# Reordering of the vector engine's work between attention output and FFN, and of the matmul order in the second FFN product

A Trainium2 kernel in raw Bass, reviewed for correctness before it was run.

## The reference

~~~python
import numpy as np
import jax
import jax.numpy as jnp
def _softmax(x, axis=-1):
    return jax.nn.softmax(x, axis=axis)
def _gelu(x):
    return jax.nn.gelu(x, approximate=True)
def _silu(x):
    return jax.nn.silu(x)
def _sigmoid(x):
    return jax.nn.sigmoid(x)
def _layernorm(x, axis=-1, eps=1e-05):
    m = jnp.mean(x, axis=axis, keepdims=True)
    v = jnp.var(x, axis=axis, keepdims=True)
    return (x - m) / jnp.sqrt(v + eps)
def _scatter_add(tgt, idx, src, axis=0):
    return tgt.at[idx].add(src)
def _segment_sum(src, seg, n):
    return jax.ops.segment_sum(src, seg, n)
kernel_name = 'mk_xattn_ffn_d1_seqx_r4_5a5a89'
def setup_inputs(seed: int=0):
    np.random.seed(seed)
    _w = jnp.asarray
    def _rec_inputs():
        import jax
        import jax.numpy as jnp
        _rk = jax.random.key(seed)
        x = -0.0002928 + 1 * jax.random.normal(jax.random.fold_in(_rk, 1), (4, 512, 256), jnp.float32)
        _lenS = 512 - jax.random.randint(jax.random.fold_in(_rk, 7), (4,), 0, max(1, 512 // 4) + 1, jnp.int32)
        _lenS2 = 512 - jax.random.randint(jax.random.fold_in(_rk, 8), (4,), 0, max(1, 512 // 4) + 1, jnp.int32)
        _ctx_1024P = jax.random.normal(jax.random.fold_in(_rk, 11), (4, 16, 256), jnp.float32)
        _ctx_1024c = jax.random.dirichlet(jax.random.fold_in(_rk, 511), 0.3 * jnp.ones((16,), jnp.float32), (4, 512))
        _ctx_1024t = jnp.einsum('bsk,bkd->bsd', _ctx_1024c, _ctx_1024P)
        _ctx_1024t = _ctx_1024t * jax.lax.rsqrt(jnp.mean(jnp.square(_ctx_1024t)) + 1e-12) * 0.953939
        ctx_1024 = -1.39393e-06 + 0.999914 * (_ctx_1024t + 0.3 * jax.random.normal(jax.random.fold_in(_rk, 611), (4, 512, 256), jnp.float32))
        return (x, ctx_1024)
    x, ctx_1024 = _rec_inputs()
    def _L0_xattn_setup():
        import jax, jax.numpy as jnp
        import numpy as np
        D_MODEL = 256
        N_HEADS = 16
        D_HEAD = D_MODEL // N_HEADS
        WINDOW = 128
        def _heads(x):
            B, S, _ = x.shape
            return x.reshape(B, S, N_HEADS, D_HEAD).transpose(0, 2, 1, 3)
        key = jax.random.key(seed)
        ks = jax.random.split(key, 11)
        B, S = (1, 1024)
        s = 1.0 / np.sqrt(D_MODEL)
        return {'query': jax.random.normal(ks[0], (B, S, D_MODEL), jnp.float32), 'key': jax.random.normal(ks[1], (B, S, D_MODEL), jnp.float32), 'value': jax.random.normal(ks[2], (B, S, D_MODEL), jnp.float32), 'Wq': jax.random.normal(ks[3], (D_MODEL, D_MODEL), jnp.float32) * s, 'bq': jnp.zeros((D_MODEL,), jnp.float32), 'Wk': jax.random.normal(ks[4], (D_MODEL, D_MODEL), jnp.float32) * s, 'bk': jnp.zeros((D_MODEL,), jnp.float32), 'Wv': jax.random.normal(ks[5], (D_MODEL, D_MODEL), jnp.float32) * s, 'bv': jnp.zeros((D_MODEL,), jnp.float32), 'Wo': jax.random.normal(ks[6], (D_MODEL, D_MODEL), jnp.float32) * s, 'bo': jnp.zeros((D_MODEL,), jnp.float32)}
    _L0_xattn_all = _L0_xattn_setup()
    _L0_xattn_in = {k: v for k, v in _L0_xattn_all.items() if k in ('Wq', 'bq', 'Wk', 'bk', 'Wv', 'bv', 'Wo', 'bo')}
    del _L0_xattn_all
    def _L0_ffn_setup():
        import jax, jax.numpy as jnp
        import numpy as np
        def _binarize(w):
            alpha = jax.lax.stop_gradient(jnp.mean(jnp.abs(w), axis=1, keepdims=True))
            bw = alpha * jnp.sign(w)
            return w + jax.lax.stop_gradient(bw - w)
        key = jax.random.key(seed)
        k1, k2, k3, k4, k5 = jax.random.split(key, 5)
        D, H = (256, 1024)
        x = jax.random.normal(k1, (64, 196, D), dtype=jnp.float32)
        w1 = jax.random.normal(k2, (H, D), dtype=jnp.float32) * 0.02
        b1 = jax.random.normal(k3, (H,), dtype=jnp.float32) * 0.02
        w2 = jax.random.normal(k4, (D, H), dtype=jnp.float32) * 0.02
        b2 = jax.random.normal(k5, (D,), dtype=jnp.float32) * 0.02
        return {'x': x, 'w1': w1, 'b1': b1, 'w2': w2, 'b2': b2}
    _L0_ffn_all = _L0_ffn_setup()
    _L0_ffn_in = {k: v for k, v in _L0_ffn_all.items() if k in ('w1', 'b1', 'w2', 'b2')}
    del _L0_ffn_all
    return {'x': x, 'ctx_1024': ctx_1024, 'L0_xattn_Wq': _L0_xattn_in['Wq'], 'L0_xattn_bq': _L0_xattn_in['bq'], 'L0_xattn_Wk': _L0_xattn_in['Wk'], 'L0_xattn_bk': _L0_xattn_in['bk'], 'L0_xattn_Wv': _L0_xattn_in['Wv'], 'L0_xattn_bv': _L0_xattn_in['bv'], 'L0_xattn_Wo': _L0_xattn_in['Wo'], 'L0_xattn_bo': _L0_xattn_in['bo'], 'L0_ffn_w1': _L0_ffn_in['w1'], 'L0_ffn_b1': _L0_ffn_in['b1'], 'L0_ffn_w2': _L0_ffn_in['w2'], 'L0_ffn_b2': _L0_ffn_in['b2']}
def reference(x, ctx_1024, L0_xattn_Wq, L0_xattn_bq, L0_xattn_Wk, L0_xattn_bk, L0_xattn_Wv, L0_xattn_bv, L0_xattn_Wo, L0_xattn_bo, L0_ffn_w1, L0_ffn_b1, L0_ffn_w2, L0_ffn_b2):
    import jax
    import jax.numpy as jnp
    def _L0_xattn_ref(query, key, value, Wq, bq, Wk, bk, Wv, bv, Wo, bo):
        import jax, jax.numpy as jnp
        import numpy as np
        D_MODEL = 256
        N_HEADS = 16
        D_HEAD = D_MODEL // N_HEADS
        WINDOW = 128
        def _heads(x):
            B, S, _ = x.shape
            return x.reshape(B, S, N_HEADS, D_HEAD).transpose(0, 2, 1, 3)
        B, S, _ = query.shape
        q = _heads(query @ Wq.T + bq)
        k = _heads(key @ Wk.T + bk)
        v = _heads(value @ Wv.T + bv)
        scores = jnp.einsum('bhqd,bhkd->bhqk', q, k) / np.sqrt(D_HEAD).astype(np.float32)
        idx = jnp.arange(S)
        local = jnp.abs(idx[:, None] - idx[None, :]) <= WINDOW // 2
        scores = jnp.where(local[None, None, :, :], scores, -jnp.inf)
        attn = jax.nn.softmax(scores, axis=-1)
        ctx = jnp.einsum('bhqk,bhkd->bhqd', attn, v)
        ctx = ctx.transpose(0, 2, 1, 3).reshape(B, S, D_MODEL)
        return ctx @ Wo.T + bo
    def _L0_ffn_ref(x, w1, b1, w2, b2):
        import jax, jax.numpy as jnp
        import numpy as np
        def _binarize(w):
            alpha = jax.lax.stop_gradient(jnp.mean(jnp.abs(w), axis=1, keepdims=True))
            bw = alpha * jnp.sign(w)
            return w + jax.lax.stop_gradient(bw - w)
        bw1 = _binarize(w1)
        h = jnp.einsum('bsd,hd->bsh', x, bw1) + b1
        h = jax.nn.gelu(h, approximate=False)
        bw2 = _binarize(w2)
        out = jnp.einsum('bsh,dh->bsd', h, bw2) + b2
        return out
    x = x + _L0_xattn_ref(_layernorm(x, axis=-1), ctx_1024, ctx_1024, L0_xattn_Wq, L0_xattn_bq, L0_xattn_Wk, L0_xattn_bk, L0_xattn_Wv, L0_xattn_bv, L0_xattn_Wo, L0_xattn_bo)
    x = x + _L0_ffn_ref(_layernorm(x, axis=-1), L0_ffn_w1, L0_ffn_b1, L0_ffn_w2, L0_ffn_b2)
    return x
_drawn_inputs = setup_inputs
def setup_inputs(seed=0):
    import zlib
    import numpy as np
    out = dict(_drawn_inputs(seed))
    spreads = {'L0_xattn_bq': (0.0, 0.377),
     'L0_xattn_bk': (0.0, 0.8),
     'L0_xattn_bv': (0.0, 0.1),
     'L0_xattn_bo': (0.0, 0.1)}
    factors = {'L0_ffn_b1': 8.0, 'L0_ffn_b2': 3.376}
    for name, (base, spread) in spreads.items():
        noise = np.random.default_rng([zlib.crc32(name.encode()), seed]).standard_normal(out[name].shape)
        drawn = base * np.exp(spread * noise) if base else spread * noise
        out[name] = jnp.asarray(drawn.astype(out[name].dtype))
    for name, factor in factors.items():
        out[name] = (out[name] * factor).astype(out[name].dtype)
    return out
~~~

## The kernel before

This version passed the check below.

Parts that the change does not touch are left out, as marked.

~~~python
from contextlib import ExitStack
import concourse.bass as bass
from concourse import mybir
ALU = mybir.AluOpType
ACT = mybir.ActivationFunctionType
AX = mybir.AxisListType
F32 = mybir.dt.float32
F32R = mybir.dt.float32r
BF16 = mybir.dt.bfloat16
P = 128
B, S, D = 4, 512, 256
H, DH = 16, 16
F = 1024
REACH = 64
EPS = 1e-5
BIG = 3.0e38
C = D // P
TT = S // P
FC = F // P
QB = 32
NB = S // QB
WB = 2 * REACH // QB + 1
WIN = WB * QB
UNITS = 4
HU = H // UNITS
PER_BANK = 3
NWIN = UNITS * NB
STEPS = -(-NWIN // PER_BANK)
AHEAD = 3
RING = 6
TPAD = REACH // QB
TJ = NB + 2 * TPAD
SCALE = DH ** -0.5
C_IDENT, C_QUAD, C_HEAD, C_DELTA, C_EDGE = 0, 128, 256, 264, 296
C_END = C_EDGE + 2 * QB
# ... lines 36 to 38 left out
def runs_of(t):
    out = []
    for u, j, slot in windows_of(t):
        if out and out[-1][0] == u:
            out[-1][2] += 1
        else:
            out.append([u, j, 1, slot])
    return out
def finished_blocks(t):
    out = []
    for u, j, n, _ in runs_of(t):
        before = max(0, j - TPAD)
        after = NB if j + n == NB else max(0, j + n - TPAD)
        if after > before:
            out.append((u, before, after))
# ... lines 54 to 63 left out
FILL_AT = {STEPS: ("k", 0), STEPS + 1: ("q", 0), STEPS + 2: ("q", 1)}
HALF = S // 2
def bank_uses(prefetch, attention=True, weights=False):
    next_scores = [(("scores of next", t), t) for t in range(AHEAD)]
    if not attention:
# ... lines 69 to 71 left out
    for t in range(STEPS + AHEAD + 1):
        if AHEAD <= t < STEPS:
            names.append((("scores", t), t % RING))
        for u in range(UNITS):
            if t - AHEAD - 1 == (NB * u) // PER_BANK:
                names.append((("context", u), 6 + u % 2))
        if prefetch and t in T1_AT:
            names.append((("norm1_t", T1_AT.index(t)), (t + 2) % RING))
        if prefetch and t in FILL_AT:
            names.append((FILL_AT[t], t % RING))
    names += [(("k", 1), 1), (("v", 0), 2)] * prefetch + [("alpha1", 3)] * weights
    names += [(("attn_out", i), (4, 5, 3, 0)[i]) for i in range(TT)]
    names += [(("v", 1), 1)] * prefetch + [("alpha2", 5)] * weights
    names += next_scores * prefetch
    names += [(("norm2_t", 0), 3), (("norm2_t", 1), 4)]
    names += [(("hidden", i), (5, 3, 4)[i % 3]) for i in range(FC)]
    return Banks(names + [(("ffn_out", i), 6 + i) for i in range(2)])
DVE_OWN = 60
def xattn_ffn_kernel(nc, x, ctx_t, wq_t, wk_t, wv_t, wo_t, w1_t, w2_t, cols, rows, consts, out):
    START, FIRST = bank_uses(True, attention=False), bank_uses(True, weights=True)
    LOOP, LAST = bank_uses(True), bank_uses(False)
    with ExitStack() as ctx:
        def sb(name, shape, dt=F32):
            return ctx.enter_context(nc.sbuf_tensor(name, shape, dt))
        def sem(name):
            return ctx.enter_context(nc.semaphore(name))
        bank = [ctx.enter_context(nc.psum_tensor(f"bank{i}", [P, 512], F32)) for i in range(8)]
# ... lines 99 to 103 left out
        w1 = raw[:, 0:C * F].rearrange("p (c n) -> p c n", c=C)
        w2 = raw[:, C * F:].rearrange("p (c n) -> p c n", c=FC)
        hid = raw[:, 0:3 * S].rearrange("p (i s) -> p i s", i=3)
        x1_b2 = raw[:, 3 * S:5 * S].rearrange("p (t d) -> p t d", t=TT)
        y = raw[:, 5 * S:7 * S].rearrange("p (t d) -> p t d", t=TT)
        sign1 = sb("sign1", [P, C, F], F32R)
        sign2 = sb("sign2", [P, FC, D], F32R)
        alpha1 = sb("alpha1", [P, FC])
        alpha2 = sb("alpha2", [P, D])
        col = sb("col", [P, 3 * C + FC])
        bo_row = sb("bo_row", [P, D])
        b2_row = sb("b2_row", [P, D])
# ... lines 116 to 146 left out
        attn_t = sb("attn_t", [P, C, S])
        x1 = sb("x1", [P, TT, D])
        stats2 = sb("stats2", [P, TT, 6])
        mv2 = sb("mv2", [P, TT, 2])
        rstd2 = sb("rstd2", [P, TT])
        norm2 = sb("norm2", [P, TT, D])
        n2_hi = sb("n2_hi", [P, C, S], F32R)
        n2_lo = sb("n2_lo", [P, C, S], F32R)
        hid_hi = sb("hid_hi", [P, 3, S], F32R)
        hid_lo = sb("hid_lo", [P, 3, S], F32R)
        const_loaded = sem("const_loaded")
        x_loaded = sem("x_loaded")
# ... lines 159 to 166 left out
        abs_ready = sem("abs_ready")
        filled = [sem(f"filled{i}") for i in range(8)]
        emptied = [sem(f"emptied{i}") for i in range(8)]
        dve_done, pool_done = sem("dve_done"), sem("pool_done")
# ... lines 171 to 176 left out
        x1_b2_ready = sem("x1_b2_ready")
        stats2_ready, rstd2_ready, norm2_ready = sem("stats2_ready"), sem("rstd2_ready"), sem("norm2_ready")
        n2_hi_ready = sem("n2_hi_ready")
        hid_hi_ready, hid_lo_ready = sem("hid_hi_ready"), sem("hid_lo_ready")
        y_ready = sem("y_ready")
        def part(tile_ap, offset, *dims):
            return bass.AP(tile_ap.tensor, tile_ap.offset + offset, [tile_ap.ap[0], *dims])
        def uses_before(plan, b, name):
            if name[0] == "scores" and name[1] < AHEAD:
                name = ("scores of next", name[1])
                if plan is FIRST:
                    plan = START
                else:
                    plan, b, name = of_last_row(plan, b, name)
            i, n = plan.place[name]
            if plan is START:
                return i, n
            if plan is FIRST:
                return i, START.uses[i] + n
            return i, (b - 1) * LOOP.uses[i] + (START.uses[i] + FIRST.uses[i] + n)
        def of_last_row(plan, b, name):
            i, _ = LOOP.place[name]
            assert FIRST.place[name] == LOOP.place[name] and FIRST.uses[i] == LOOP.uses[i]
            return LOOP, b - 1, name
        def wait_filled(eng, plan, b, name):
            i, before = uses_before(plan, b, name)
            eng.wait_ge(filled[i], before + 1)
            return i
        def wait_read(eng, plan, b, name):
            i, before = uses_before(plan, b, name)
            eng.wait_ge(emptied[i], before + 1)
        class Own:
            def __init__(self, eng, done):
                self.eng, self.done, self.base, self.n = eng, done, 0, 0
            def mark(self, ins):
                self.n += 1
                return ins.then_inc(self.done, 1)
            def wait(self):
                self.eng.wait_ge(self.done, self.base + self.n)
# ... lines 216 to 250 left out
        def _(pool):
            own = Own(pool, pool_done)
            def rstd(stats_ready, made, ready, mv, dst, tiles):
                pool.wait_ge(stats_ready, made)
                own.mark(pool.tensor_tensor(dst[:, tiles], mv[:, tiles, 1], eps[:, tiles], ALU.add))
                own.wait()
                pool.tensor_tensor(dst[:, tiles], dst[:, tiles], minus_half[:, tiles],
                                   ALU.pow).then_inc(ready, 1)
            def add_row(dst, src, row, ready):
                pool.tensor_tensor(dst, src, part(row[:, :], 0, [0, TT], [1, D]), ALU.add).then_inc(ready, 1)
            def k_diag_odd(plan, b, m):
                wait_read(pool, plan, b, ("k", m))
                for p in range(HU):
# ... lines 264 to 266 left out
                    if p == 0:
                        i = pool.tensor_tensor(dst, keys, part(mask, 0, [0, NB], [0, QB]), ALU.mult)
                    else:
                        i = pool.tensor_scalar(dst, keys, mask, 1.0, ALU.mult, ALU.mult)
                i.then_inc(k_diag_pool, 1)
# ... lines 272 to 276 left out
            def iteration(plan, b):
                prefetch = plan is not LAST
                if prefetch:
                    rstd(stats1_ready, b + 2, rstd1_ready, mv1, rstd1, slice(0, TT))
                for m in range(C):
                    for half in range(2):
                        add_bv(b, m, half)
                for half in range(2):
                    rstd(stats2_ready, 2 * b + (half + 1), rstd2_ready, mv2, rstd2,
                         slice(TT // 2 * half, TT // 2 * (half + 1)))
                if prefetch:
                    k_diag_odd(plan, b, 0)
                wait_read(pool, plan, b, ("attn_out", TT - 1))
                if plan is FIRST:
                    wait_filled(pool, plan, b, "alpha2")
                add_row(x1_b2, x1[:, :, :], b2_row, x1_b2_ready)
                if prefetch:
                    k_diag_odd(plan, b, 1)
                    add_row(x_bo[:, :, :], x_in[:, :, :], bo_row, x_bo_ready)
# ... lines 296 to 305 left out
            add_row(x_bo[:, :, :], x_in[:, :, :], bo_row, x_bo_ready)
            iteration(FIRST, 0)
            before = own.n
            with pool.Fori(1, B - 1) as b:
# ... lines 310 to 315 left out
        def _(act):
# ... lines 317 to 325 left out
            def exp_step(plan, b, t):
                act.wait_ge(shifted, b * STEPS + (t + 1))
                i, _ = uses_before(plan, b, ("scores", t))
                w = WIN * len(windows_of(t))
                act.activation(probs[:, t % 3, :, :].rearrange("p a b -> p (a b)")[:, 0:w],
                               bank[i][:, 0:w], ACT.Exp, scale=SCALE).then_inc(emptied[i], 1)
            def num_den(plan, b, u, half):
# ... lines 333 to 338 left out
                act.activation(den[r:r + 64, q], bank[i][64 - r:128 - r, q],
                               ACT.Identity).then_inc(emptied[i] if half else half_read, 1)
            def size_of_weights(n):
                if n == 0:
# ... lines 343 to 345 left out
            def iteration(plan, b):
                prefetch = plan is not LAST
                for t in range(STEPS + 2):
                    if t < STEPS:
                        exp_step(plan, b, t)
                    if prefetch and t + AHEAD in FILL_AT:
                        project_bias(plan, b, *FILL_AT[t + AHEAD])
                    for u in range(UNITS):
                        if t == last_step(u) + 2:
                            num_den(plan, b, u, 0)
                            num_den(plan, b, u, 1)
                    if prefetch and t + AHEAD in T1_AT:
                        copy_norm1_t(plan, b, T1_AT.index(t + AHEAD))
                    if plan is FIRST and 12 <= t < 16:
                        size_of_weights(t - 12)
                    if plan is not FIRST and t == 6:
                        act.wait_ge(y_ready, b)
                        act.dma_start(tokens(out, (b - 1) * (S * D)), y[:, :, :]).then_inc(y_free, 16)
                if prefetch:
                    project_bias(plan, b, "k", 1)
                for c in range(C):
                    i = wait_filled(act, plan, b, ("norm2_t", c))
                    act.activation(n2_hi[:, c, :], bank[i][:, :], ACT.Identity).then_inc(n2_hi_ready, 1)
                if plan is FIRST:
                    wait_read(act, plan, b, "alpha1")
                for i in range(FC):
                    k = wait_filled(act, plan, b, ("hidden", i))
                    act.activation(hid[:, i % 3, :], bank[k][:, :], ACT.Gelu, bias=b1[:, i:i + 1],
                                   scale=alpha1[:, i:i + 1]).then_inc(emptied[k], 1)
                    wait_read(act, plan, b, ("hidden", i))
                    act.activation(hid_hi[:, i % 3, :], hid[:, i % 3, :],
                                   ACT.Identity).then_inc(hid_hi_ready, 1)
            act.wait_ge(const_loaded, 32)
            for m in range(C):
# ... lines 380 to 385 left out
            act.sem_inc(y_free, 16)
            iteration(FIRST, 0)
            with act.Fori(1, B - 1) as b:
                iteration(LOOP, b)
# ... lines 390 to 394 left out
        def _(dve):
            own = Own(dve, dve_done)
            def statistics(src, stats, mv, stats_ready, tiles):
                for t in tiles:
                    own.mark(dve.bn_stats(stats[:, t, :], src[:, t, :]))
                own.wait()
                dve.memset(wait_slot[:, :], 0.0)
                for t in tiles:
                    i = dve.bn_aggr(mv[:, t, :], stats[:, t, :])
                i.then_inc(stats_ready, 1)
            def normalize(src, mv, rstd, dst, rstd_ready, made, ready, tiles):
                dve.wait_ge(rstd_ready, made)
                for t in tiles:
                    i = dve.tensor_scalar(dst[:, t, :], src[:, t, :], mv[:, t, 0:1], rstd[:, t:t + 1],
                                          ALU.subtract, ALU.mult)
# ... lines 410 to 433 left out
                i = wait_filled(dve, plan, b, (("scores", "scores of next")[rows_on], t))
                for u, j, n, slot in runs_of(t):
                    own.mark(dve.tensor_reduce(
                        part_max[:, u % 2, j + TPAD:j + TPAD + n, :].rearrange("p a b -> p (a b)"),
                        bank[i][:, WIN * slot:WIN * (slot + n)].rearrange("p (a b) -> p a b", b=QB),
                        AX.X, ALU.max, apply_transpose=True))
                own.wait()
                for u, i0, i1 in finished_blocks(t):
                    first = part_max[:, u % 2, i0, WB - 1:WB]
                    last = own.mark(dve.tensor_reduce(
                        neg_max[:, u % 2, i0:i1],
                        part(first, 0, [WB, i1 - i0], [WB - 1, WB]),
                        AX.X, ALU.max, negate=True))
                own.wait()
                for u, i0, i1 in finished_blocks(t):
                    n = i1 - i0
                    last = dve.tensor_tensor(
                        max_diag[:, u % 2, REACH + QB * i0:REACH + QB * i1].rearrange("p (a b) -> p a b", b=QB),
                        part(delta, 0, [0, n], [1, QB]),
                        part(neg_max[:, u % 2, i0:i1], 0, [1, n], [0, QB]), ALU.mult)
                last.then_inc(max_ready, 1)
            def reciprocal(q):
                own.mark(dve.reciprocal(den[:, q], den[:, q]))
            def divide(m, half):
                own.wait()
                q = slice(HALF * half, HALF * (half + 1))
                dve.tensor_tensor(num[:, m, q], num[:, m, q], den[:, q], ALU.mult).then_inc(ctx_raw_ready, 1)
            def wait_num_den(plan, b, m, half):
                if half:
                    wait_read(dve, plan, b, ("context", 2 * m))
                    wait_read(dve, plan, b, ("context", 2 * m + 1))
                else:
                    dve.wait_ge(half_read, UNITS * b + (2 * m + 2))
            def sign_of_weights(n):
                if n == 0:
                    dve.wait_ge(w12_loaded, 32)
                neg = x1[:, :, :].rearrange("p t d -> p (t d)")
                w = raw[:, TT * D * n:TT * D * (n + 1)]
                sign = (sign1, sign2)[n // 2][:, :, :].rearrange("p a b -> p (a b)")
                if n:
                    dve.wait_ge(signs_ready, n)
                own.mark(dve.tensor_scalar(neg, w, 0.0, None, ALU.is_lt))
                own.wait()
                dve.scalar_tensor_tensor(out=sign[:, TT * D * (n % 2):TT * D * (n % 2 + 1)], in0=w, scalar=0.0,
                                         in1=neg, op0=ALU.is_gt, op1=ALU.subtract).then_inc(signs_ready, 1)
            def mean_size(plan, name, dst, count):
                i = wait_filled(dve, plan, 0, name)
                dve.tensor_scalar(dst[:, :], bank[i][:, 0:dst.shape[1]], 1.0 / count, None,
                                  ALU.mult).then_inc(emptied[i], 1)
            def residual(plan, b, i):
                k = wait_filled(dve, plan, b, ("attn_out", i))
                dve.tensor_tensor(x1[:, i, :], bank[k][:, 0:D], x_bo[:, i, :], ALU.add).then_inc(emptied[k], 1)
            def statistics2(plan, b, half):
                tiles = range(TT // 2 * half, TT // 2 * (half + 1))
                for i in tiles:
                    residual(plan, b, i)
                for i in tiles:
                    wait_read(dve, plan, b, ("attn_out", i))
                statistics(x1, stats2, mv2, stats2_ready, tiles)
            def scale_out(plan, b, i):
                k = wait_filled(dve, *of_last_row(plan, b, ("ffn_out", i)))
                dve.tensor_tensor(norm2[:, 2 * i:2 * i + 2, :], bank[k][:, :].rearrange("p (t d) -> p t d", d=D),
                                  part(alpha2[:, :], 0, [0, 2], [1, D]), ALU.mult).then_inc(emptied[k], 1)
            def finish_row(plan, b):
                for i in range(2):
                    wait_read(dve, *of_last_row(plan, b, ("ffn_out", i)))
                dve.wait_ge(x1_b2_ready, b)
                dve.wait_ge(y_free, 16 * b)
                dve.tensor_tensor(y[:, :, :], norm2[:, :, :], x1_b2[:, :, :], ALU.add).then_inc(y_ready, 1)
            def iteration(plan, b):
                prefetch = plan is not LAST
                recip_at = (last_step(1) + AHEAD + 3, last_step(1) + AHEAD + 5)
                if plan is not FIRST:
                    for i in range(2):
                        scale_out(plan, b, i)
                for t in range(AHEAD, STEPS):
                    step_max(plan, b, t)
                    if plan is not FIRST and t == 4:
                        finish_row(plan, b)
                    if prefetch and t == 5:
                        dve.wait_ge(x_loaded, 16 * b + 32)
                        statistics(x_in, stats1, mv1, stats1_ready, range(TT))
                    if prefetch and t == 7:
                        normalize(x_in, mv1, rstd1, norm1, rstd1_ready, b + 2, norm1_ready, range(TT))
                    if plan is FIRST and 8 <= t < 12:
                        sign_of_weights(t - 8)
                    for half in range(2):
                        for piece in range(2):
                            if t == recip_at[half] + piece:
                                if piece == 0:
                                    wait_num_den(plan, b, 0, half)
                                q0 = HALF * half + HALF // 2 * piece
                                reciprocal(slice(q0, q0 + HALF // 2))
                                if piece == 1:
                                    divide(0, half)
                if prefetch:
                    k_diag_even(plan, b, 0, range(HU))
                for half in range(2):
                    wait_num_den(plan, b, 1, half)
                    reciprocal(slice(HALF * half, HALF * (half + 1)))
                    divide(1, half)
                dve.wait_ge(x_bo_ready, b + 1)
                statistics2(plan, b, 0)
                if prefetch:
                    v_transpose(plan, b, 0)
                if plan is FIRST:
                    mean_size(plan, "alpha1", alpha1, D)
                normalize(x1, mv2, rstd2, norm2, rstd2_ready, 2 * b + 1, norm2_ready, range(TT // 2))
                statistics2(plan, b, 1)
                normalize(x1, mv2, rstd2, norm2, rstd2_ready, 2 * b + 2, norm2_ready, range(TT // 2, TT))
                if prefetch:
                    v_transpose(plan, b, 1)
                for c in range(C):
                    i, _ = uses_before(plan, b, ("norm2_t", c))
                    dve.wait_ge(n2_hi_ready, C * b + (c + 1))
                    dve.tensor_tensor(n2_lo[:, c, :], bank[i][:, :], n2_hi[:, c, :].bitcast(F32),
                                      ALU.subtract).then_inc(emptied[i], 1)
                if plan is FIRST:
                    mean_size(plan, "alpha2", alpha2, F)
                for i in range(FC):
                    if prefetch:
                        heads = range(0, 2) if i in (3, 6) else range(2, HU)
                        if i < AHEAD:
                            step_max(plan, b, i, 1)
                        elif i < 5:
                            v_place(plan, b, 0, heads)
                        elif i == 5:
                            k_diag_even(plan, b, 1, range(HU))
                        else:
                            v_place(plan, b, 1, heads)
                    dve.wait_ge(hid_hi_ready, b * FC + (i + 1))
                    dve.tensor_tensor(hid_lo[:, i % 3, :], hid[:, i % 3, :], hid_hi[:, i % 3, :].bitcast(F32),
                                      ALU.subtract).then_inc(hid_lo_ready, 1)
            dve.memset(part_max[:, :, :, :], -BIG)
            dve.memset(max_diag[:, :, :].bitcast(F32), 0.0)
            dve.memset(q_t[:, :, 0:REACH], 0.0)
            dve.memset(q_t[:, :, REACH + S:], 0.0)
            dve.wait_ge(x_loaded, 16)
            statistics(x_in, stats1, mv1, stats1_ready, range(TT))
            dve.wait_ge(const_loaded, 32)
            dve.tensor_copy(quad_ones[:, :], const[:, C_QUAD:C_QUAD + P])
            dve.tensor_copy(ident16[:, :], ident)
            dve.tensor_copy(edge16[:, :, :].rearrange("p a b -> p (a b)"),
                            const[:, C_EDGE:C_END]).then_inc(tables_ready, 1)
            normalize(x_in, mv1, rstd1, norm1, rstd1_ready, 1, norm1_ready, range(TT))
            for m in range(C):
                k_diag_even(START, 0, m, range(HU))
            dve.wait_ge(zeros_ready, 1)
            for m in range(C):
                for u in (2 * m, 2 * m + 1):
                    dve.tensor_copy(part(v_ones[:, u, 0, 64 * (1 - u % 2):], 0, [P, NB], [DH, HU], [1, DH]),
                                    part(const[:, C_QUAD:], 0, [0, NB], [QB, HU], [0, DH]))
                v_transpose(START, 0, m)
                v_place(START, 0, m, range(HU))
            for t in range(AHEAD):
                step_max(START, -1, t, 1)
            iteration(FIRST, 0)
            before = own.n
            with dve.Fori(1, B - 1) as b:
                own.enter((b - 1) * DVE_OWN + before)
                iteration(LOOP, b)
                assert own.n == DVE_OWN, own.n
            own.enter((B - 2) * DVE_OWN + before)
            iteration(LAST, B - 1)
            for i in range(2):
                scale_out(LAST, B, i)
            finish_row(LAST, B)
        @block.tensor
        def _(pe):
            def take(plan, b, name):
                i, before = uses_before(plan, b, name)
                if not (isinstance(before, int) and before == 0):
                    pe.wait_ge(emptied[i], before)
                return i
            def transpose_norm(plan, b, kind, src, c, tiles=range(TT)):
                i, _ = uses_before(plan, b, (kind, c))
                if 0 in tiles:
                    take(plan, b, (kind, c))
                for t in tiles:
                    ins = pe.transpose(bank[i][:, P * t:P * (t + 1)], src[:, t, P * c:P * (c + 1)], ident)
                if TT - 1 in tiles:
                    ins.then_inc(filled[i], 1)
            def project(plan, b, kind, m):
                w, src = {"q": (wq, norm1_t), "k": (wk, ctx_in), "v": (wv, ctx_in)}[kind]
                i = take(plan, b, (kind, m))
                for c in range(C):
                    ins = pe.matmul(bank[i][:, :], w[:, c, P * m:P * (m + 1)], src[:, c, :],
                                    start=(c == 0), stop=(c == C - 1))
                ins.then_inc(filled[i], 1)
            def scores(plan, b, t, rows_on=0):
                i = take(plan, b, (("scores", "scores of next")[rows_on], t))
                b = b + rows_on
                n = len(windows_of(t))
# ... lines 627 to 629 left out
                for u, j, slot in windows_of(t):
                    if j == 0 and u % 2 == 0:
                        pe.wait_ge(k_diag_dve, C * b + (u // 2 + 1))
                    if j == 0 and u % 2 == 1:
                        pe.wait_ge(k_diag_pool, C * b + (u // 2 + 1))
                    w0 = 1 if j < TPAD else 0
                    w1_ = WB - 1 if j >= NB - TPAD else WB
                    ins = pe.matmul(bank[i][:, WIN * slot + QB * w0:WIN * slot + QB * w1_],
                                    k_diag[:, u, j, :], q_t[:, u // 2, QB * (j + w0):QB * (j + w1_)],
                                    start=False, stop=False, skip_group_check=True)
                ins.then_inc(filled[i], 1)
            def shift(plan, b, t):
                i, _ = uses_before(plan, b, ("scores", t))
                u, j, _ = windows_of(t)[-1]
                last = NB * u + min(j + 2 * TPAD, NB - 1)
                pe.wait_ge(max_ready, b * STEPS + (last // PER_BANK + 1))
                for u, j, n, slot in runs_of(t):
                    ins = pe.matmul(bank[i][:, WIN * slot:WIN * (slot + n)], quad_ones[:, :],
                                    part(max_diag[:, u % 2, QB * j:QB * j + 1], 0, [QB, n], [1, WIN]),
                                    start=False, stop=True, skip_group_check=True)
                ins.then_inc(shifted, 1)
            def context(plan, b, t):
                wait_read(pe, plan, b, ("scores", t))
                for u, j, slot in windows_of(t):
                    if j == 0:
                        take(plan, b, ("context", u))
                        pe.wait_ge(v_ready, C * b + (u // 2 + 1))
                    i, _ = uses_before(plan, b, ("context", u))
                    i0, i1 = max(0, j - TPAD), min(NB, j + TPAD + 1)
                    w0 = i0 - j + TPAD
                    ins = pe.matmul(bank[i][:, QB * i0:QB * i1], v_ones[:, u, j, :],
                                    probs[:, t % 3, slot, QB * w0:QB * (w0 + i1 - i0)],
                                    start=(j == 0), stop=(j == NB - 1), skip_group_check=True)
                    if j == NB - 1:
                        ins.then_inc(filled[i], 1)
            def attention_out(plan, b, i):
                pe.wait_ge(attn_ready, 2 * C * b + (2 * C - 1 + i // (TT // 2)))
                k = take(plan, b, ("attn_out", i))
                for m in range(C):
                    ins = pe.matmul(bank[k][:, 0:D], attn_t[:, m, P * i:P * (i + 1)], wo[:, m, :],
                                    start=(m == 0), stop=(m == C - 1))
                ins.then_inc(filled[k], 1)
            def sums_of_sizes(plan, which):
                k = take(plan, 0, which)
                pe.wait_ge(abs_ready, 2 if which == "alpha1" else 4)
                for i in range(FC):
                    if which == "alpha1":
                        for c in range(C):
                            ins = pe.matmul(bank[k][:, i:i + 1], w1[:, c, P * i:P * (i + 1)], ones[:, 0:1],
                                            start=(c == 0), stop=(c == C - 1))
                    else:
                        ins = pe.matmul(bank[k][:, 0:D], ones[:, :], w2[:, i, :],
                                        start=(i == 0), stop=(i == FC - 1))
                ins.then_inc(filled[k], 1)
            def hidden(plan, b, i):
                k = take(plan, b, ("hidden", i))
                for half in (n2_hi, n2_lo):
                    for c in range(C):
                        if i == 0 and half is n2_hi:
                            pe.wait_ge(n2_hi_ready, C * b + (c + 1))
                        if i == 0 and half is n2_lo:
                            wait_read(pe, plan, b, ("norm2_t", c))
                        ins = pe.matmul(bank[k][:, :], sign1[:, c, P * i:P * (i + 1)], half[:, c, :],
                                        start=(c == 0 and half is n2_hi),
                                        stop=(c == C - 1 and half is n2_lo))
                ins.then_inc(filled[k], 1)
            def ffn_out(plan, b, i):
                pe.wait_ge(hid_hi_ready, b * FC + (i + 1))
                pe.wait_ge(hid_lo_ready, b * FC + (i + 1))
                for t in range(TT):
                    k, _ = uses_before(plan, b, ("ffn_out", t // 2))
                    if i == 0 and t % 2 == 0:
                        take(plan, b, ("ffn_out", t // 2))
                    for half in (hid_hi, hid_lo):
                        ins = pe.matmul(bank[k][:, D * (t % 2):D * (t % 2 + 1)],
                                        half[:, i % 3, P * t:P * (t + 1)], sign2[:, i, :],
                                        start=(i == 0 and t % 2 == 0 and half is hid_hi),
                                        stop=(i == FC - 1 and half is hid_lo), skip_group_check=True)
                    if i == FC - 1 and t % 2:
                        ins.then_inc(filled[k], 1)
            def iteration(plan, b):
                prefetch = plan is not LAST
                for t in range(AHEAD, STEPS + AHEAD + 1):
                    if AHEAD <= t < STEPS:
                        scores(plan, b, t)
                    if t > AHEAD:
                        context(plan, b, t - AHEAD - 1)
                    if AHEAD <= t < STEPS + AHEAD:
                        shift(plan, b, t - AHEAD)
                    if prefetch and t in T1_AT:
                        if t == T1_AT[0]:
                            pe.wait_ge(norm1_ready, b + 2)
                        transpose_norm(plan, b, "norm1_t", norm1, T1_AT.index(t))
                    if prefetch and t in FILL_AT:
                        if t == STEPS:
                            for c in range(C):
                                wait_read(pe, plan, b, ("norm1_t", c))
                            pe.wait_ge(ctx_loaded, 16 * b + 32)
                        project(plan, b, *FILL_AT[t])
                if plan is FIRST:
                    pe.wait_ge(wo_loaded, 16)
                if prefetch:
                    project(plan, b, "k", 1)
                    project(plan, b, "v", 0)
                if plan is FIRST:
                    sums_of_sizes(plan, "alpha1")
                for i in range(TT):
                    attention_out(plan, b, i)
                if prefetch:
                    project(plan, b, "v", 1)
                if plan is FIRST:
                    sums_of_sizes(plan, "alpha2")
                if prefetch:
                    scores(plan, b, 0, 1)
                for half in range(2):
                    if half and prefetch:
                        for t in range(1, AHEAD):
                            scores(plan, b, t, 1)
                    pe.wait_ge(norm2_ready, 2 * b + (half + 1))
                    for c in range(C):
                        transpose_norm(plan, b, "norm2_t", norm2, c,
                                       range(TT // 2 * half, TT // 2 * (half + 1)))
                for i in range(FC + 2):
                    if i < FC:
                        hidden(plan, b, i)
                    if i >= 2:
                        ffn_out(plan, b, i - 2)
            pe.wait_ge(ctx_loaded, 16)
            pe.wait_ge(wk_loaded, 16)
            for m in range(C):
                project(START, 0, "k", m)
            pe.wait_ge(const_loaded, 32)
            pe.wait_ge(norm1_ready, 1)
            for c in range(C):
                transpose_norm(START, 0, "norm1_t", norm1, c)
# ... lines 765 to 776 left out
            for t in range(AHEAD):
                scores(START, -1, t, 1)
            iteration(FIRST, 0)
            with pe.Fori(1, B - 1) as b:
                iteration(LOOP, b)
            iteration(LAST, B - 1)
def kernel(x, ctx_1024, L0_xattn_Wq, L0_xattn_bq, L0_xattn_Wk, L0_xattn_bk, L0_xattn_Wv, L0_xattn_bv,
# ... lines 784 to 813 left out
    args = [nc.dram_tensor(name, a.shape, mybir.dt.from_np(a.dtype), kind="ExternalInput").ap()
            for name, a in arrays.items()]
    out = nc.dram_tensor("y_out", (B, S, D), F32, kind="ExternalOutput").ap()
# ... lines 817 to 820 left out
~~~

## The change

The change shortens the path from the attention output projection to the FFN. On the vector engine all four residual adds are issued early so that their banks come free sooner, and both value transposes move into the gap while the second half's reciprocal root is computed. On the tensor engine `ffn_out` runs all matmuls on the high parts first, so it need wait only for `hid_hi_ready` before starting and for `hid_lo_ready` later. The arithmetic is meant to stay the same.

~~~diff
--- before.py
+++ after.py
@@ -485,10 +485,8 @@
                 dve.tensor_tensor(x1[:, i, :], bank[k][:, 0:D], x_bo[:, i, :], ALU.add).then_inc(emptied[k], 1)
             def statistics2(plan, b, half):
                 tiles = range(TT // 2 * half, TT // 2 * (half + 1))
                 for i in tiles:
-                    residual(plan, b, i)
-                for i in tiles:
                     wait_read(dve, plan, b, ("attn_out", i))
                 statistics(x1, stats2, mv2, stats2_ready, tiles)
             def scale_out(plan, b, i):
                 k = wait_filled(dve, *of_last_row(plan, b, ("ffn_out", i)))
@@ -532,18 +530,22 @@
                     wait_num_den(plan, b, 1, half)
                     reciprocal(slice(HALF * half, HALF * (half + 1)))
                     divide(1, half)
                 dve.wait_ge(x_bo_ready, b + 1)
+                halves = (range(TT // 2), range(TT // 2, TT))
+                for i in halves[0]:
+                    residual(plan, b, i)
                 statistics2(plan, b, 0)
+                for i in halves[1]:
+                    residual(plan, b, i)
+                if plan is FIRST:
+                    mean_size(plan, "alpha1", alpha1, D)
+                normalize(x1, mv2, rstd2, norm2, rstd2_ready, 2 * b + 1, norm2_ready, halves[0])
+                statistics2(plan, b, 1)
                 if prefetch:
                     v_transpose(plan, b, 0)
-                if plan is FIRST:
-                    mean_size(plan, "alpha1", alpha1, D)
-                normalize(x1, mv2, rstd2, norm2, rstd2_ready, 2 * b + 1, norm2_ready, range(TT // 2))
-                statistics2(plan, b, 1)
-                normalize(x1, mv2, rstd2, norm2, rstd2_ready, 2 * b + 2, norm2_ready, range(TT // 2, TT))
-                if prefetch:
                     v_transpose(plan, b, 1)
+                normalize(x1, mv2, rstd2, norm2, rstd2_ready, 2 * b + 2, norm2_ready, halves[1])
                 for c in range(C):
                     i, _ = uses_before(plan, b, ("norm2_t", c))
                     dve.wait_ge(n2_hi_ready, C * b + (c + 1))
                     dve.tensor_tensor(n2_lo[:, c, :], bank[i][:, :], n2_hi[:, c, :].bitcast(F32),
@@ -693,21 +695,20 @@
                                         start=(c == 0 and half is n2_hi),
                                         stop=(c == C - 1 and half is n2_lo))
                 ins.then_inc(filled[k], 1)
             def ffn_out(plan, b, i):
-                pe.wait_ge(hid_hi_ready, b * FC + (i + 1))
-                pe.wait_ge(hid_lo_ready, b * FC + (i + 1))
-                for t in range(TT):
-                    k, _ = uses_before(plan, b, ("ffn_out", t // 2))
-                    if i == 0 and t % 2 == 0:
-                        take(plan, b, ("ffn_out", t // 2))
-                    for half in (hid_hi, hid_lo):
+                for half in (hid_hi, hid_lo):
+                    pe.wait_ge(hid_hi_ready if half is hid_hi else hid_lo_ready, b * FC + (i + 1))
+                    for t in range(TT):
+                        k, _ = uses_before(plan, b, ("ffn_out", t // 2))
+                        if i == 0 and t % 2 == 0 and half is hid_hi:
+                            take(plan, b, ("ffn_out", t // 2))
                         ins = pe.matmul(bank[k][:, D * (t % 2):D * (t % 2 + 1)],
                                         half[:, i % 3, P * t:P * (t + 1)], sign2[:, i, :],
                                         start=(i == 0 and t % 2 == 0 and half is hid_hi),
                                         stop=(i == FC - 1 and half is hid_lo), skip_group_check=True)
-                    if i == FC - 1 and t % 2:
-                        ins.then_inc(filled[k], 1)
+                        if i == FC - 1 and t % 2 and half is hid_lo:
+                            ins.then_inc(filled[k], 1)
             def iteration(plan, b):
                 prefetch = plan is not LAST
                 for t in range(AHEAD, STEPS + AHEAD + 1):
                     if AHEAD <= t < STEPS:
~~~

## The check

The check is the build for the chip, then a run in the instruction-level simulator with its race detector on. The run must end, and the outputs must be finite and agree with the reference within bounds. The ways it can end:

A. it passes
B. a data race: two accesses to the same memory (SBUF, PSUM or DRAM) that nothing orders, a PSUM bank conflict among them
C. a semaphore race: a wait that different increments can meet, or an increment or clear that is not ordered with a wait and can change what the wait sees
D. deadlock or hang: instructions wait on each other for ever, whether the build finds the cycle, the simulator stops, or the run times out
E. NaN or inf turns up in an output or on the way
F. wrong values: finite, but they differ from the reference by more than the check allows
G. a read of memory that was never written or still holds another tile's data, or an access out of bounds
H. the build refuses the kernel: no space, an operand or instruction that the hardware rules do not allow, or a check of the builder such as low-precision accumulation
I. the chip stops the program with an error

## The review, before the run

**Bank 3 in the first row (least trusted place).** `bank_uses` lays out the tail of the `FIRST` plan as k1 on bank 1, v0 on bank 2, `("alpha1", 3)`, then `attn_out` on `(4, 5, 3, 0)[i]`. Bank 3 is therefore used by `alpha1` and next by `attn_out` 2.

- Let N be the uses of bank 3 before `alpha1`. `sums_of_sizes(plan, "alpha1")` needs `emptied[3] >= N` and raises `filled[3]` to N+1.
- `attention_out(plan, b, 2)` calls `take`, which is `pe.wait_ge(emptied[i], before)` with before = N+1.
- The only increment that brings `emptied[3]` to N+1 is the one in `mean_size(plan, "alpha1", alpha1, D)` on the vector engine.

The old vector order was residuals 0 and 1, statistics, `v_transpose` 0, `mean_size` of alpha1, `normalize`, then residuals 2 and 3 inside `statistics2(plan, b, 1)`. The bank was emptied before anything waited for `attn_out` 2.

The new order is residuals 0 and 1, `statistics2(plan, b, 0)`, `for i in halves[1]: residual(plan, b, i)`, and only then `mean_size`. `residual(FIRST, 0, 2)` does `wait_filled`, so it needs `filled[3] >= N+2`. The tensor engine supplies that only by finishing `attention_out` 2, which waits for `emptied[3] >= N+1`. That increment sits behind the blocked residual in the vector engine's in-order stream.

This is a closed cycle of two engines. The scalar engine cannot break it: it only waits on `alpha1` through `wait_read`, and the increment belongs to `mean_size`. Pool gets past `rstd` of half 0, then waits for `stats2_ready` of half 1, which never comes. The cycle is reached in `iteration(FIRST, 0)`, before any changed `ffn_out` call runs.

**LOOP and LAST rows.** There is no `alpha1` use, so `attn_out` 2 and 3 wait only for earlier reads of banks 3 and 0. No cycle is found there.

**v_transpose moved later.** Bank 2 (v0) is next needed by the next row's scores 2, and bank 1 (v1) by scores 1. The tensor engine issues both after the first half of `norm2_t`, which needs `norm2_ready` at 2b+1. That `normalize` still precedes both transposes, and v1 needs only k1 emptied by the scalar engine. Safe.

**x1 and statistics.** Statistics of tiles 0 and 1 still follow `wait_read` of `attn_out` 0 and 1. Tiles 2 and 3 are waited for in `statistics2(plan, b, 1)`. Residuals write disjoint tiles of `x1`. Safe.

**Counts.** `stats2_ready` and `norm2_ready` rise twice per row as before. The number of `own.mark` calls is unchanged, so the `DVE_OWN` assertion holds.

**ffn_out accumulation.** For `i == 0`, the `hid_hi` matmul at t = 0 starts bank 6 and the one at t = 2 starts bank 7. The t = 1 and t = 3 columns find cleared bits and overwrite, and `hid_lo` then accumulates. Each bank has one start, so the written-bits rule holds. `filled` rises once per bank, on the last `hid_lo` matmul at t = 1 and t = 3.

**hid, hid_hi and hid_lo reuse.** `hidden(i+3)` is issued after `ffn_out(i)`, which still waits for `hid_lo_ready` before it ends. The slot modulo 3 is free when the scalar engine sees hidden i+3 filled. Safe.

**Shapes, dtypes, numerics.** No operand changes. In `ffn_out` the order of the matmuls moves, but for each i every column still adds `hid_hi` and then `hid_lo`, as before.

The wait cycle is forced by program order and does not depend on timing, so every run must stop there. No changed access before that point is left unordered.

Chances: A 3%, B 1%, C 1%, D 93%, E 0.5%, F 0.5%, G 0.5%, H 0.5%, I 0%.

Forecast: D

## The result

The version deadlocked.

~~~text
DeadlockException: Deadlock detected!
simulate(): machine quiescent with 26 timeline(s) still parked — deadlock:
  core 0 I-134: parked on SemWait { wait: SyncWait { sync_type: semaphore, id: 145, ant_name: Some("stats2_ready"), wait_mode: sem_ge_imm, wait_value: Some(2), wait_reg: None }, receive_overhead_ns: 35 }
  core 0 I-136: parked on DeviceAcquire { device: Engine { engine: Pool, component: WAIT_STAGE }, role: OTHER, parts: DeviceParts { mask: 65535, mode: 0 } }
  core 0 I-138: parked on DeviceAcquire { device: Engine { engine: Pool, component: WAIT_STAGE }, role: OTHER, parts: DeviceParts { mask: 65535, mode: 0 } }
  core 0 I-139: parked on DeviceAcquire { device: Engine { engine: Pool, component: WAIT_STAGE }, role: OTHER, parts: DeviceParts { mask: 65535, mode: 0 } }
  core 0 I-140: parked on DeviceAcquire { device: Engine { engine: Pool, component: WAIT_STAGE }, role: OTHER, parts: DeviceParts { mask: 65535, mode: 0 } }
  core 0 I-141: parked on DeviceAcquire { device: Engine { engine: Pool, component: WAIT_STAGE }, role: OTHER, parts: DeviceParts { mask: 65535, mode: 0 } }
  core 0 I-143: parked on DeviceAcquire { device: Engine { engine: Pool, component: WAIT_STAGE }, role: OTHER, parts: DeviceParts { mask: 65535, mode: 0 } }
  core 0 I-2068: parked on DeviceAcquire { device: Engine { engine: PE, component: WAIT_STAGE }, role: OTHER, parts: DeviceParts { mask: 65535, mode: 0 } }
  core 0 I-2068: parked on SemWait { wait: SyncWait { sync_type: semaphore, id: 125, ant_name: Some("emptied3"), wait_mode: sem_ge_imm, wait_value: Some(7), wait_reg: None }, receive_overhead_ns: 29 }
  core 0 I-2069: parked on DeviceAcquire { device: Engine { engine: PE, component: WAIT_STAGE }, role: OTHER, parts: DeviceParts { mask: 65535, mode: 0 } }
  core 0 I-2071: parked on DeviceAcquire { device: Engine { engine: PE, component: WAIT_STAGE }, role: OTHER, parts: DeviceParts { mask: 65535, mode: 0 } }
  core 0 I-352: parked on SemWait { wait: SyncWait { sync_type: semaphore, id: 117, ant_name: Some("filled3"), wait_mode: sem_ge_imm, wait_value: Some(9), wait_reg: None }, receive_overhead_ns: 8 }
  core 0 I-354: parked on DeviceAcquire { device: Engine { engine: Activation, component: WAIT_STAGE }, role: OTHER, parts: DeviceParts { mask: 65535, mode: 0 } }
  core 0 I-356: parked on DeviceAcquire { device: Engine { engine: Activation, component: WAIT_STAGE }, role: OTHER, parts: DeviceParts { mask: 65535, mode: 0 } }
[cut]
~~~

## The repair

A later version passed the same check. Against the failing version:

~~~diff
--- before.py
+++ after.py
@@ -529,22 +529,22 @@
                 for half in range(2):
                     wait_num_den(plan, b, 1, half)
                     reciprocal(slice(HALF * half, HALF * (half + 1)))
                     divide(1, half)
                 dve.wait_ge(x_bo_ready, b + 1)
                 halves = (range(TT // 2), range(TT // 2, TT))
                 for i in halves[0]:
                     residual(plan, b, i)
                 statistics2(plan, b, 0)
+                if plan is FIRST:
+                    mean_size(plan, "alpha1", alpha1, D)
                 for i in halves[1]:
                     residual(plan, b, i)
-                if plan is FIRST:
-                    mean_size(plan, "alpha1", alpha1, D)
                 normalize(x1, mv2, rstd2, norm2, rstd2_ready, 2 * b + 1, norm2_ready, halves[0])
                 statistics2(plan, b, 1)
                 if prefetch:
                     v_transpose(plan, b, 0)
                     v_transpose(plan, b, 1)
                 normalize(x1, mv2, rstd2, norm2, rstd2_ready, 2 * b + 2, norm2_ready, halves[1])
                 for c in range(C):
                     i, _ = uses_before(plan, b, ("norm2_t", c))
                     dve.wait_ge(n2_hi_ready, C * b + (c + 1))
~~~

## Why

The fault is the order of two pieces of vector-engine work in the first row. After the change, `residual` for tiles 2 and 3 is issued before `mean_size(plan, "alpha1", alpha1, D)`. `residual` of tile 2 and `mean_size` both read PSUM bank 3, and the tensor engine fills that bank for them in the opposite order.

`bank_uses` with `weights=True` appends `[("alpha1", 3)]` and then `attn_out` on `(4, 5, 3, 0)[i]`. On bank 3, `alpha1` is therefore followed directly by `attn_out` 2, and `("norm2_t", 0)` comes after that. The tool message gives the numbers.

- The wait on `emptied3` with `wait_value: Some(7)` is `take` in `attention_out` for tile 2. Seven earlier uses must have been read, and the seventh is `alpha1`.
- `alpha1` raises `filled3` to 7, `attn_out` 2 would raise it to 8, and `norm2_t` 0 would raise it to 9.
- The Activation wait on `filled3` for 9 is the `wait_filled` for `norm2_t` 0, which fits this count.

The two streams in code order are these.

- **Tensor engine:** `sums_of_sizes(plan, "alpha1")`, then `attention_out` 0 and 1, then `attention_out` 2, which is the waiter. It needs the read of `alpha1`.
- **Vector engine:** residuals 0 and 1, `statistics2(plan, b, 0)`, then `residual` 2, then `mean_size`. The increment of `emptied3` to 7 sits in `mean_size`, behind `residual` 2. That residual needs `filled3` at 8, which only the blocked `attention_out` 2 can supply.

Each engine waits for something that stands later in the other's stream. The rest follows from this. Pool passes `rstd` for half 0 and parks on `stats2_ready` for 2, because `statistics2(plan, b, 1)` is never reached. Activation parks at `norm2_t` 0, because the tensor engine never gets to that transpose.

The old code issued residuals 2 and 3 inside the second `statistics2`, after `mean_size`, so the cycle did not exist.

The repair moves the two lines `if plan is FIRST:` and `mean_size(plan, "alpha1", alpha1, D)` above `for i in halves[1]:`. This cures the cycle. In the tensor stream `alpha1` is filled before `attention_out` 0. By the time residuals 0 and 1 have run, `mean_size` cannot be held up by its bank. It raises `emptied3` to 7, `attention_out` 2 proceeds, and `residual` 2 gets its fill. No wait was weakened or removed.

The early residuals, the moved `v_transpose` calls and the new `ffn_out` order all stay in the version that passed, so none of them causes the fault by itself. LOOP and LAST have no `alpha1` use on bank 3, and the moved lines run only in FIRST.

Two things are not settled directly. The message is cut before any vector-engine line, so the wait on `filled3` for 8 is inferred from the code, the Pool line and the repair. The absolute count of 7 cannot be recomputed, because parts of the bank plan are left out. Only the step from `alpha1` to the next use matters.

## On a chip

A chip would hang too, in the first row, because each engine runs its own stream and both waits depend on increments that are never reached. This rests on the code and on the Trainium skill's page "Debugging Trainium Hangs", which names an unsatisfiable set of semaphore waits as a cause of hangs and describes the execution timeout that follows. A chip run was not run.

## The review in hindsight

The review was right. The deciding step was to list the users of bank 3 in plan order, `alpha1` and then `attn_out` 2, and set that beside the new vector order. It found that the increment "sits behind the blocked residual in the vector engine's in-order stream". With N = 6 its symbols match the tool: `emptied3` at 7 for the tensor engine. Its forecast that Pool would wait for `stats2_ready` of half 1 also matches.

One remark is incomplete. It says the scalar engine "only waits on `alpha1` through `wait_read`". In the run that engine is parked earlier, at the fill of `norm2_t` 0 on the same bank. The conclusion is unaffected, since the scalar engine holds nothing the cycle needs.

## What to carry to other kernels

When reads of a shared PSUM bank are moved on one engine, list that bank's uses in the order in which the producer fills them. Check that the consumer empties them in the same order. Do this separately for each variant of the loop body, since a use that exists only in the first row can close a cycle that the steady rows do not have. A hoisted read deadlocks if the read that must free its bank for that fill stands behind it in the same in-order stream.
